# A change to a kernel

A Trainium2 kernel in raw Bass. Each change is traced through the code before it is run; then its result is given, and at the end why.

## The inputs

From the reference program:

~~~python
kernel_name = 'mk_gps_d1_gnn_r8_198a88'
~~~

The reference program's inputs, by name, type and shape:

~~~text
x: float32 [6250, 256]
src: int32 [206250]
dst: int32 [206250]
edge_attr_16: float32 [206250, 16]
L0_gnn_W1: float32 [256, 256]
L0_gnn_b1: float32 [256]
L0_gnn_W2: float32 [256, 256]
L0_gnn_b2: float32 [256]
L0_gnn_eps: float32 [1]
L0_mix_Wq: float32 [256, 256]
L0_mix_Wkv: float32 [512, 256]
L0_mix_Wproj: float32 [256, 256]
L0_mix_bproj: float32 [256]
L0_ffn_W_ih: float32 [1024, 256]
L0_ffn_W_hh: float32 [1024, 256]
L0_ffn_b_ih: float32 [1024]
L0_ffn_b_hh: float32 [1024]
L0_ffn_W_lin: float32 [2, 256]
L0_ffn_b_lin: float32 [2]
L0_ffn_fw_att: float32 [1, 256]
L0_ffn_bw_att: float32 [1, 256]
~~~

## The kernel

This version passes the check below. Parts that the changes do not touch are left out, as marked.

~~~python
from contextlib import ExitStack
import concourse.bass as bass
from concourse import mybir
F32 = mybir.dt.float32
BF16 = mybir.dt.bfloat16
I32 = mybir.dt.int32
ALU = mybir.AluOpType
ACT = mybir.ActivationFunctionType
AX = mybir.AxisListType.X
ds = bass.ds
P = 128
N, D = 6250, 256
E = 206250
TP = 125
NT = N // TP
BN = 250
NB = N // BN
EPS = 1e-5
XCH = 5
XT = NT // XCH
EB = 2048
EJ = EB // P
NS = -(-E // EB)
ETAIL = E - (NS - 1) * EB
WIN = 128
WSHIFT = 7
G4 = 4 * D
LS = 50
CH = N // LS
HC = 2 * CH
TOL2 = float(2.0 ** -16) ** 2
COUNT_FROM_ONE = ("m_mm", "pj_ps", "step_done", "pool_tick", "xt_A", "xt_agg", "pj_act", "h_v", "so_act", "k_v", "q_v",
                  "mix_st", "pass_mm", "pre_st0", "pre_st1", "hh_v")
BIG = 12800
def build(nc, a, out):
    x, src, dst = a["x"], a["src"], a["dst"]
    xn_d = nc.dram_tensor("xn_rows", (N + 1, D), F32).ap()
    mix_d = nc.dram_tensor("x_plus_mix", (NB, P, 2 * BN), F32).ap()
    pre_d = nc.dram_tensor("gates_of_x", (LS, P, 4 * HC), F32).ap()
    win_d = nc.dram_tensor("windows", (NS, 2), I32).ap()
    with ExitStack() as ctx:
        def sb(name, cols, dt=F32, parts=P):
            return ctx.enter_context(nc.sbuf_tensor(name, [parts, cols], dt))
        def sem(name):
            return ctx.enter_context(nc.semaphore(name))
# ... lines 46 to 56 left out
        hs = bufB[:, 0:(LS + 1) * HC].rearrange("p (t c j) -> p t c j", c=2, j=CH)
# ... lines 58 to 68 left out
        wihv, whhv = (w[:, :].rearrange("p (k o) -> p k o", k=2) for w in (wih, whh))
# ... lines 70 to 79 left out
        ones = sb("ones", P)
# ... lines 81 to 99 left out
        tick = sb("tick", 32)
        ctxb = sb("ctxb", 2 * P)[:, :].rearrange("p (a n) -> p a n", a=2)
        ksb = sb("ksb", 2 * P)[:, :].rearrange("p (a n) -> p a n", a=2)
        worst, good, flag = sb("worst", 1), sb("good", 1), sb("flag", 1, I32)
# ... lines 104 to 120 left out
        tg_c = [scr[:, 512 * v:512 * v + 2 * HC].rearrange("p (a n) -> p a n", a=2) for v in (0, 1)]
        s_if = scr[:, 1024:1024 + 2 * HC].rearrange("p (a n) -> p a n", a=2)
        s_o, th = scr[:, 1536:1536 + HC], scr[:, 1536 + HC:1536 + 2 * HC]
        prod = scr[:, 2048:2048 + 2 * HC].rearrange("p (a n) -> p a n", a=2)
        init_c = scr[:, 2560:2560 + HC].rearrange("p (c j) -> p c j", c=2)
        h_low = scr[:, 2816:2816 + HC].bitcast(BF16).rearrange("p (u c j) -> p u c j", u=2, c=2)
        pre_kept = [[w[:, 0:2 * HC].rearrange("p (g n) -> p g n", g=2) for w in pair] for pair in ((wq, wk), (wv, wp))]
        dif = src_buf[:, G4:G4 + 4 * (CH - 1)].bitcast(F32).rearrange("p (a j) -> p a j", a=4)
        lg0, gsel = [scr[:, v * BN:(v + 1) * BN] for v in range(2)], scr[:, 512:512 + BN]
        suf, res = part[2:4], part[4:6]
        outs = [w[0:TP, :].rearrange("p (t d) -> p t d", d=D) for w in (wq, wk)]
        psum = ctx.enter_context(nc.psum_tensor("psum", [P, 8, 512], F32))
        def half(t, m):
            return t[:, :, m * CH:(m + 1) * CH]
        def half_gates(u, m, pair):
            return psum[:, 4 * u + 2 * pair + m, 0:HC].rearrange("p (g j) -> p g j", g=2)
        def fill_to(u, pair):
            return psum[:, 4 * u + 2 * pair:4 * u + 2 * pair + 2, 0:HC].rearrange("p m (g j) -> p m g j", g=2)
        def bank(b, c=2, w=BN, parts=P):
            return psum[0:parts, b, 0:c * w].rearrange("p (c n) -> p c n", c=c)
        S = {n: sem(n) for n in (
            "ld_edges", "ld_w", "ld_w12", "ld_small", "ld_bias", "src_filled", "ident_ok", "const_ok", "const_v",
            "edge_v", "rel_ok", "win_st", "win_ok", "tr_ps", "tr_sb", "ln_v", "ln_std", "ln_r", "std_act", "eps_v", "xn_ok", "xn_st", "filled",
            "bias_v", "bias_mv", "agg_zero",
            "idx_ok", "pool_tick", "gat0", "gat1", "oh_ok", "pass_mm", "agg_v", "step_done",
            "xr_ld0", "xr_ld1", "xt_ps", "xt_agg", "xt_slot", "xt_A", "k_ps", "k_neg", "k_act", "q_neg", "k_v", "m_mm",
            "ctx_sb", "ctx_z", "ctx_ps", "ctx_v",
            "q_ps", "q_act", "q_v", "nd_ps", "nd_v", "pj_ps", "pj_act", "mix_st", "x2_ld0", "x2_ld1",
            "y1_ps", "y1_act", "mx_ld0", "mx_ld1", "y2_ps", "x1_v", "mean_ps", "xc_v", "sq_act", "var_ps", "var_v", "xs_v",
            "st_v", "g_mm", "i_mm", "f_mm", "o_mm", "si_act", "sf_act", "so_act", "prod_v", "c_v", "th_act", "h_v",
            "sw_d", "sw_v", "cnt_mm", "cnt_z", "flag_v", "w_low", "pre_mm", "kept_v", "pre_st0", "pre_st1", "pre_ld0", "pre_ld1",
            "hif_mm", "hgo_mm", "htg_act", "hc_v", "hth_act", "hh_v", "fill_a", "fill_d",
            "pe_swept", "lin_v", "lg_mm", "lg_act", "lg_g", "lg_v", "cum_v", "suf_act", "t_v", "out_mm", "out_act", "out_st0", "out_st1")}
        ld_x = [sem(f"ld_x{q}") for q in range(XCH)]
        groups = []
        for g in range(EJ // 4):
            groups.append(([dst_f[:, (4 * g + j) * P:(4 * g + j + 1) * P] for j in range(4)], NS,
                           relT[:, 4 * g:4 * g + 4, :], "edge"))
# ... lines 159 to 169 left out
        def gnn_schedule(e, step):
            with e.Fori(0, NT // 2) as i:
                for u in range(2):
                    step(2 * i + u, u, "tile", 2 * i + u)
            step(None, None, "context", None)
            with e.Fori(0, (NB - 1) // 2) as i:
                for v in range(2):
                    step(NT + 4 * i + 2 * v, 0, "block", 2 * i + v, v)
                    step(NT + 4 * i + 2 * v + 1, 1, None, None)
            step(NT + 2 * NB - 2, 0, "block", NB - 1, 0)
            for s in range(NT + 2 * NB - 1, NS):
                step(s, s % 2, None, None)
        GATE_ORDER = (2, 0, 1, 3)
        HALF_ORDER = (0, 1, 2, 3)
        def skewed(e, iteration, stages):
            first = stages + 1
            for i in range(first):
                iteration(i, i % 2)
            pairs = (NB - first) // 2
            with e.Fori(0, pairs) as r:
                for u in range(2):
                    iteration(first + 2 * r + u, (first + u) % 2, inner=True)
            for i in range(first + 2 * pairs, NB + stages - 1):
                iteration(i, i % 2)
# ... lines 194 to 222 left out
            def step(s, u, what, b, v=0):
                if what == "tile":
                    sp.wait_ge(S["m_mm"], 1 + b)
                    sp.dma_start(xr_s[u], xn_d[ds(b * TP, TP), :]).then_inc(S[f"xr_ld{u}"], 16)
                if what == "block":
                    sp.wait_ge(S["pj_ps"], 1 + b)
                    sp.dma_start(x2[v],
                                 x[ds(b * BN, BN), :].rearrange("(t p) d -> p t d", p=TP)).then_inc(S[f"x2_ld{v}"], 16)
                    sp.wait_ge(S["pj_act"], 1 + b + 1)
                    sp.dma_start(mix_d[ds(b, 1), :, :].rearrange("b p n -> p (b n)"),
                                 mixo[:, :]).then_inc(S["mix_st"], 16)
# ... lines 234 to 238 left out
            def tail(i, par, inner=False):
                if inner or i < NB:
                    if inner or i >= 2:
                        sp.wait_ge(S["x1_v"], 2 * (i - 1))
                    sp.dma_start(mixi[par], mix_d[ds(i, 1), :, :].rearrange("b p (c n) -> p (b c) n", c=2)).then_inc(S[f"mx_ld{par}"], 16)
# ... lines 244 to 254 left out
            def store(i, par):
                sp.wait_ge(S["out_act"], i + 1)
                sp.dma_start(out[ds(i * BN, BN), :].rearrange("(t p) d -> p t d", p=TP), outs[par]).then_inc(S[f"out_st{par}"], 16)
# ... lines 258 to 294 left out
            def step(s, u, what, b, v=0):
                if what == "context":
                    return
                first = isinstance(s, int) and s < 2
                if not first:
                    pool.wait_ge(S["step_done"], 1 + s)
                pool.wait_ge(S["pool_tick"], 1 + s)
                pool.tensor_copy(idx[:, u, :], srcT[:, :, ds(s, 1)].rearrange("p j s -> p (j s)")).then_inc(S["idx_ok"], 1)
                pool.wait_ge(S["idx_ok"], s + 1)
                pool.tensor_tensor(tick[0:1, 0:1], ones[0:1, 0:1], ones[0:1, 0:1], ALU.add
                                   ).then_inc(S["pool_tick"], 1)
                for j in range(EJ):
                    pool.indirect_dma_start(out=gath[:, u, j, :], out_offset=None, in_=xn_d,
                                            in_offset=bass.IndirectOffsetOnAxis(ap=idx[:, u, j:j + 1], axis=0)
                                            ).then_inc(S[f"gat{u}"], 16)
# ... lines 310 to 314 left out
        def _(pe):
# ... lines 316 to 440 left out
            def gate_bank(u, m):
                return psum[:, 4 * u + m // 2, (m % 2) * CH:(m % 2 + 1) * CH]
            def project(t, u):
                for g in GATE_ORDER:
                    mm(psum[:, 4 * u + g, 0:HC], bias24[:, :], sel24[:, g * HC:(g + 1) * HC],
                       start=True, stop=False, skip_group_check=True)
                    for m in (2 * g, 2 * g + 1):
                        for c in range(2):
                            last = mm(gate_bank(u, m), wihv[:, c, m * P:(m + 1) * P],
                                      ls_in[:, ds(t, 1), c, :].rearrange("p t j -> p (t j)"),
                                      start=False, stop=False, skip_group_check=True)
                    last.then_inc(S["pre_mm"], 1)
            def recur(weights, h, u, gates, done):
                for m in gates:
                    for c in range(2):
                        last = mm(gate_bank(u, m), weights[c][:, m * P:(m + 1) * P], h[c],
                                  start=False, stop=(c == 1), skip_group_check=True)
                last.then_inc(done, 1)
            def first_step(t, u):
                h = [h_low[:, u, c, :] for c in range(2)]
                pe.wait_ge(S["h_v"], 1 + t)
                pe.wait_ge(S["kept_v"], 4 * t + 1)
                recur(whb, h, u, (4, 5), S["g_mm"])
                pe.wait_ge(S["kept_v"], 4 * t + 2)
                recur(whb, h, u, (0, 1), S["i_mm"])
                pe.wait_ge(S["kept_v"], 4 * t + 3)
                recur(whb, h, u, (2, 3), S["f_mm"])
                pe.wait_ge(S["kept_v"], 4 * t + 4)
                recur(whb, h, u, (6, 7), S["o_mm"])
                pe.wait_ge(S["so_act"], 1 + t)
# ... lines 471 to 474 left out
                    first_step(2 * i + u, u)
                    project(2 * i + u + 1, 1 - u)
            first_step(LS - 2, 0)
            project(LS - 1, 1)
            first_step(LS - 1, 1)
            pe.wait_ge(S["st_v"], 7)
            def half_mm(u, m, gate, k, h):
                slot = {0: (1, 0), 1: (1, 1), 2: (0, 0), 3: (0, 1)}[gate]
                return mm(half_gates(u, m, slot[0])[:, slot[1], :], whhv[:, k, (2 * gate + m) * P:(2 * gate + m + 1) * P], h,
                          start=False, stop=(k == 1), skip_group_check=True)
            def time_step(done, t, u):
                h = [hs[:, ds(t, 1), c, :].rearrange("p t j -> p (t j)") for c in range(2)]
                pe.wait_ge(S["fill_a"], done + 1)
                pe.wait_ge(S["fill_d"], done + 1)
                pe.wait_ge(S["hh_v"], 2 * done + 1)
                for g in HALF_ORDER:
                    half_mm(u, 0, g, 0, h[0])
                for g in HALF_ORDER[0:2]:
                    half_mm(u, 1, g, 0, h[0])
                pe.wait_ge(S["hh_v"], 2 * done + 2)
                half_mm(u, 0, 0, 1, h[1])
                half_mm(u, 0, 1, 1, h[1]).then_inc(S["hif_mm"], 1)
                half_mm(u, 0, 2, 1, h[1])
                half_mm(u, 0, 3, 1, h[1]).then_inc(S["hgo_mm"], 1)
                for g in HALF_ORDER[2:4]:
                    half_mm(u, 1, g, 0, h[0])
                half_mm(u, 1, 0, 1, h[1])
                half_mm(u, 1, 1, 1, h[1]).then_inc(S["hif_mm"], 1)
                half_mm(u, 1, 2, 1, h[1])
                half_mm(u, 1, 3, 1, h[1]).then_inc(S["hgo_mm"], 1)
            k_r_, go = pe.alloc_register("pe_sweeps"), pe.alloc_register("pe_go")
            pe.reg_mov(k_r_, 0)
            pe.reg_mov(go, CH)
            with pe.While(lambda: pe.snap(go) > pe.snap(k_r_)):
                kv = pe.snap(k_r_)
                base = pe.snap(kv * LS)
                with pe.Fori(0, LS // 2) as i:
                    for u in range(2):
                        time_step(pe.snap(base + 2 * i + u), 2 * i + u, u)
                pe.wait_ge(S["sw_v"], kv + 1)
                pe.wait_ge(S["cnt_z"], kv + 1)
                mm(psum[0:1, 6, 400:401], good[:, :], ones[:, 0:1], start=False, stop=True,
                   skip_group_check=True).then_inc(S["cnt_mm"], 1)
                pe.wait_ge(S["flag_v"], kv + 1)
                pe.reg_add(k_r_, kv, 1)
                pe.reg_mov(go, pe.value_load(flag[0:1, 0:1], min_val=0, max_val=CH))
            mm(psum[0:1, 5, 0:1], ones[:, 0:1], ones[:, 0:1], start=True, stop=True).then_inc(S["pe_swept"], 1)
            pe.wait_ge(S["lin_v"], 1)
            def logits(i, par, first):
                if not first:
                    pe.wait_ge(S["lg_g"], i - 1)
                for l in range(2):
                    for k in range(2):
                        last = mm(psum[:, 6 + par, l * BN:(l + 1) * BN], lin_rep[:, 2 * l + k, :],
                                  hs[:, ds(2 * i + 1, 2), k, :], start=(k == 0), stop=(k == 1))
                last.then_inc(S["lg_mm"], 1)
# ... lines 531 to 536 left out
            def rows(i, par, first):
                pe.wait_ge(S["t_v"], 4 * i + 4)
                if not first:
                    pe.wait_ge(S["out_act"], i - 1)
                for t in range(2):
                    for c in range(2):
                        last = pe.transpose(psum[0:TP, par, t * D + c * P:t * D + (c + 1) * P],
                                            res[par][:, c, t * TP:(t + 1) * TP], ident[:, :])
                last.then_inc(S["out_mm"], 1)
# ... lines 546 to 552 left out
        def _(act):
            fn = act.activation
            act.wait_ge(S["eps_v"], 1)
            for n, (blocks, rows, to, kind) in enumerate(groups):
# ... lines 557 to 561 left out
                act.wait_ge(S["tr_ps"], n + 1)
                fn(to, psum[:, 4 + n % 4, :].rearrange("p (j n) -> p j n", j=4)[:, :, 0:rows], ACT.Copy).then_inc(S["tr_sb"], 1)
            act.wait_ge(S["ld_small"], 128)
            def elu_parts(e, r, z, negated, done, b):
                fn(e, z, ACT.Relu, scale=-1.0).then_inc(S[negated], 1)
                fn(r, z, ACT.Relu)
                act.wait_ge(S[negated], b + 1)
                fn(e, e, ACT.Exp, scale=-1.0).then_inc(S[done], 1)
            def step(s, u, what, b, v=0):
                if what == "tile":
                    act.wait_ge(S["xt_ps"], b + 1)
                    act.wait_ge(S["xt_agg"], 1 + b)
                    fn(xt_s[u], bank(2 + u, 2, TP), ACT.Copy).then_inc(S["xt_slot"], 1)
                    act.wait_ge(S["xt_slot"], b + 1)
                    fn(xnT[:, :, ds(b * TP, TP)], xt_s[u], ACT.Copy).then_inc(S["xt_A"], 1)
                    act.wait_ge(S["k_ps"], b + 1)
                    act.wait_ge(S["k_v"], 1 + b)
                    elu_parts(k_e, k_r, psum[0:TP, 4 + u, 0:D], "k_neg", "k_act", b)
                if what == "block":
                    act.wait_ge(S["q_ps"], b + 1)
                    act.wait_ge(S["q_v"], 1 + b)
                    elu_parts(part[0], part[1], bank(2), "q_neg", "q_act", b)
                    act.wait_ge(S["pj_ps"], 1 + b + 1)
                    act.wait_ge(S["mix_st"], 1 + b * 16)
                    for m in range(2):
                        last = fn(mixo[:, m * BN:(m + 1) * BN], bank(5)[:, m, :], ACT.Identity, bias=bpc[:, m:m + 1])
                    last.then_inc(S["pj_act"], 1)
            gnn_schedule(act, step)
            def tail(i, par, inner=False):
                ok = lambda s: inner or 0 <= i - s < NB
                if ok(0):
# ... lines 593 to 595 left out
                    for m in range(2):
                        fn(y1[par][:, m, :], bank(par)[:, m, :], ACT.Relu, bias=b1c[:, m:m + 1]).then_inc(S["y1_act"], 1)
                if ok(2):
                    b, q = i - 2, par
                    act.wait_ge(S["xc_v"], b + 1)
                    if inner or b >= 2:
                        act.wait_ge(S["var_ps"], b - 1)
                    fn(sq[q], xc[q], ACT.Square).then_inc(S["sq_act"], 1)
                if ok(3):
                    b, q = i - 3, 1 - par
                    act.wait_ge(S["var_ps"], b + 1)
                    if inner or b >= 2:
                        act.wait_ge(S["var_v"], b - 1)
                    fn(sd[q], psum[:, 6 + q, 0:BN], ACT.Sqrt, bias=eps_ln[:, :]).then_inc(S["std_act"], 1)
            skewed(act, tail, 4)
            act.wait_ge(S["st_v"], 4)
            def time_step(now, u):
                act.wait_ge(S["g_mm"], now)
                fn(tg_c[u][:, 0, :], psum[:, 4 * u + 2, 0:HC], ACT.Tanh)
                act.wait_ge(S["i_mm"], now)
                fn(s_if[:, 0, :], psum[:, 4 * u, 0:HC], ACT.Sigmoid).then_inc(S["si_act"], 1)
                act.wait_ge(S["f_mm"], now)
                fn(s_if[:, 1, :], psum[:, 4 * u + 1, 0:HC], ACT.Sigmoid).then_inc(S["sf_act"], 1)
                act.wait_ge(S["o_mm"], now)
                fn(s_o[:, :], psum[:, 4 * u + 3, 0:HC], ACT.Sigmoid).then_inc(S["so_act"], 1)
                act.wait_ge(S["c_v"], now)
                fn(th[:, :], tg_c[1 - u][:, 1, :], ACT.Tanh).then_inc(S["th_act"], 1)
            with act.Fori(0, LS // 2) as i:
                for u in range(2):
                    time_step(act.snap(2 * i + u + 1), u)
            for v in range(2):
                act.wait_ge(S[f"pre_st{v}"], 1 + 16 * (LS // 2 - 1))
            act.wait_ge(S["kept_v"], 4 * LS)
            def fill(u, gates):
                fn(fill_to(u, 0), gates[1].rearrange("p g (m j) -> p m g j", m=2), ACT.Copy).then_inc(S["fill_a"], 1)
            def half_gates_out(done, u, m):
                n = 2 * done + m + 1
                act.wait_ge(S["hif_mm"], n)
                fn(half(s_if, m), half_gates(u, m, 1), ACT.Sigmoid)
                act.wait_ge(S["hgo_mm"], n)
                fn(tg_c[u][:, 0, m * CH:(m + 1) * CH], half_gates(u, m, 0)[:, 0, :], ACT.Tanh).then_inc(S["htg_act"], 1)
                fn(s_o[:, m * CH:(m + 1) * CH], half_gates(u, m, 0)[:, 1, :], ACT.Sigmoid)
            def half_cell(done, u, m):
                act.wait_ge(S["hc_v"], 2 * done + m + 1)
                fn(th[:, m * CH:(m + 1) * CH], tg_c[1 - u][:, 1, m * CH:(m + 1) * CH], ACT.Tanh).then_inc(S["hth_act"], 1)
            def sweep_step(done, u):
                for m in range(2):
                    half_gates_out(done, u, m)
                    half_cell(done, u, m)
            def fetch(done, t, u):
                act.wait_ge(S["fill_a"], done + 1)
                act.wait_ge(S["fill_d"], done + 1)
                act.dma_start(pre_in[u].rearrange("p g n -> p (g n)"),
                              pre_d[ds(t + 2, 1), :, :].rearrange("t p n -> (t p) n")).then_inc(S[f"pre_ld{u}"], 16)
            kept = [[w[:, :, :] for w in pre_kept[v]] for v in range(2)]
# ... lines 651 to 655 left out
            with act.While(lambda: act.snap(go) > act.snap(k_r_)):
# ... lines 657 to 662 left out
                with act.Fori(0, LS // 2 - 2) as i:
                    for u in (1, 0):
                        t = 2 * i + 2 - u
                        done = act.snap(base + t)
                        fetch(done, t, u)
                        act.wait_ge(S[f"pre_ld{1 - u}"], 16 * (before + i) + 16)
                        act.wait_ge(S["hth_act"], 2 * done)
                        fill(1 - u, loaded[1 - u])
                        sweep_step(done, u)
                done = act.snap(base + LS - 3)
                fetch(done, LS - 3, 1)
                act.wait_ge(S["pre_ld0"], 16 * before + 16 * (LS // 2 - 1))
                act.wait_ge(S["hth_act"], 2 * done)
                fill(0, loaded[0])
                sweep_step(done, 1)
                done = act.snap(base + LS - 2)
                act.wait_ge(S["pre_ld1"], 16 * before + 16 * (LS // 2 - 1))
                act.wait_ge(S["hth_act"], 2 * done)
                fill(1, loaded[1])
                sweep_step(done, 0)
                done = act.snap(base + LS - 1)
                act.wait_ge(S["hth_act"], 2 * done)
                fill(0, kept[0])
                sweep_step(done, 1)
                act.wait_ge(S["flag_v"], kv + 1)
                act.reg_add(k_r_, kv, 1)
                act.reg_mov(go, act.value_load(flag[0:1, 0:1], min_val=0, max_val=CH))
            def logits(i, par, first):
                act.wait_ge(S["lg_mm"], i + 1)
                if not first:
                    act.wait_ge(S["lg_g"], i - 1)
                fn(lg0[par], psum[:, 6 + par, 0:BN], ACT.Identity, bias=blc[:, 0:1]).then_inc(S["lg_act"], 1)
            logits(0, 0, True)
            logits(1, 1, True)
# ... lines 697 to 701 left out
            def suffix(i, par):
                if not isinstance(i, int) or i >= 2:
                    act.wait_ge(S["t_v"], 4 * i - 4)
                for c in range(2):
                    last = fn(suf[par][:, c, :], cum[:, c, ds(i * BN + 1, BN)], ACT.Identity, bias=tbw[:, c:c + 1],
                              scale=nbw[:, c:c + 1])
                last.then_inc(S["suf_act"], 1)
            def rows_out(i, par):
                act.wait_ge(S["out_mm"], i + 1)
                if not isinstance(i, int) or i >= 2:
                    act.wait_ge(S[f"out_st{par}"], 8 * (i - par))
                fn(outs[par], psum[0:TP, par, :].rearrange("p (t d) -> p t d", t=2), ACT.Copy).then_inc(S["out_act"], 1)
            suffix(0, 0)
            for i in (1, 2):
# ... lines 716 to 721 left out
            rows_out(NB - 1, (NB - 1) % 2)
        @block.vector
        def _(dve):
            tt, ts, stt = dve.tensor_tensor, dve.tensor_scalar, dve.scalar_tensor_tensor
            dve.memset(eps_ln[:, :], EPS).then_inc(S["eps_v"], 1)
            for c, n in enumerate(COUNT_FROM_ONE, 8):
                dve.memset(tick[0:1, c:c + 1], 0.0).then_inc(S[n], 2 if n == "hh_v" else 1)
            dve.memset(src_i[96:NS, :], N).then_inc(S["src_filled"], 1)
            dve.memset(ident[:, :], 0.0).then_inc(S["filled"], 1)
            dve.memset(sel24[0:8, :], 0.0).then_inc(S["filled"], 1)
            dve.memset(ones[:, :], 1.0)
            dve.memset(zrow, 0.0).then_inc(S["filled"], 1)
            dve.wait_ge(S["ld_edges"], 80)
# ... lines 735 to 739 left out
            dve.tensor_copy(win_i[0:NS, 0:1], mn[0:NS, :]).then_inc(S["edge_v"], 1)
            tt(win_i[0:NS, 2:3], mx[0:NS, :], mn[0:NS, :], ALU.subtract).then_inc(S["edge_v"], 1)
            dve.wait_ge(S["edge_v"], 4)
            ts(win_i[0:NS, 3:4], win_i[0:NS, 2:3], WSHIFT, None, ALU.arith_shift_right).then_inc(S["edge_v"], 1)
            ts(dst_f, dst_f, mn[0:NS, 0:1], None, ALU.subtract).then_inc(S["rel_ok"], 1)
            dve.wait_ge(S["edge_v"], 5)
            ts(win_i[0:NS, 1:2], win_i[0:NS, 3:4], 1.0, None, ALU.add).then_inc(S["edge_v"], 1)
            dve.tensor_copy(src_f, src_i).then_inc(S["rel_ok"], 1)
            def row_stats(q):
                dve.wait_ge(ld_x[q], 16)
                for t in range(XT):
                    last = dve.bn_stats(stats[0:TP, 6 * t:6 * t + 6], x_rows[:, q * XT + t, :])
                last.then_inc(S["ln_v"], 1)
                dve.wait_ge(S["ln_v"], 2 * q + 1)
                for t in range(XT):
                    last = dve.bn_aggr(mv[q % 2][0:TP, 2 * t:2 * t + 2], stats[0:TP, 6 * t:6 * t + 6])
                last.then_inc(S["ln_v"], 1)
                dve.wait_ge(S["ln_v"], 2 * q + 2)
            def row_norm(q):
                dve.wait_ge(S["ln_std"], q + 1)
                dve.reciprocal(rstd[q % 2][0:TP, :], rstd[q % 2][0:TP, :]).then_inc(S["ln_r"], 1)
                dve.wait_ge(S["ln_r"], q + 1)
                for t in range(XT):
                    last = ts(x_rows[:, q * XT + t, :], x_rows[:, q * XT + t, :], mv[q % 2][0:TP, 2 * t:2 * t + 1],
                              rstd[q % 2][0:TP, t:t + 1], ALU.subtract, ALU.mult)
                last.then_inc(S["xn_ok"], 1)
                dve.wait_ge(S["xn_ok"], q + 1)
# ... lines 767 to 798 left out
            def step(s, u, what, b, v=0):
                if what == "context":
                    dve.wait_ge(S["m_mm"], 1 + NT)
                    dve.tensor_copy(MT[:, :], psum[:, 6, :]).then_inc(S["ctx_sb"], 1)
                    dve.tensor_copy(ksum[:, :], psum[:, 7, 0:D]).then_inc(S["ctx_sb"], 1)
                    dve.memset(ctxb[:, :, :], 0.0).then_inc(S["ctx_z"], 1)
                    dve.memset(ksb[:, :, :], 0.0).then_inc(S["ctx_z"], 1)
                    dve.wait_ge(S["ctx_z"], 2)
                    dve.wait_ge(S["ctx_ps"], 1)
                    for h in range(2):
                        for g in range(4):
                            q = slice(32 * g, 32 * g + 32)
                            dve.tensor_copy(ctxb[q, h, q], psum[q, 2, h * P + 32 * g:h * P + 32 * g + 32])
                            last = dve.tensor_copy(ksb[q, h, q], psum[q, 3, h * P + 32 * g:h * P + 32 * g + 32])
                    last.then_inc(S["ctx_v"], 1)
                    return
                base = dve.value_load(win_row[0:1, ds(s * 2, 1)], min_val=0, max_val=N - 1)
                n = dve.value_load(win_row[0:1, ds(s * 2 + 1, 1)], min_val=1, max_val=NT)
                p0 = dve.snap(passes)
                with dve.Fori(0, n) as k:
                    dve.wait_ge(S["pass_mm"], 1 + p0 + k)
                    stt(onehot, relT[:, :, ds(s, 1)].broadcast_to([P, EJ, WIN]), pass_off[:, ds(k, 1)],
                        iota_f[:, :].unsqueeze(1).broadcast_to([P, EJ, WIN]), ALU.subtract, ALU.is_equal).then_inc(S["oh_ok"], 1)
                    dve.wait_ge(S["pass_mm"], 1 + p0 + k + 1)
                    at = nc.s_assert_within(base + k * WIN, 0, N - 1,
                                            skip_runtime_bounds_check_because="it is at most the largest of dst")
                    w = agg[:, :, ds(at, WIN)]
                    tt(w, psum[:, 0, 0:2 * WIN].rearrange("p (c w) -> p c w", c=2), w, ALU.add).then_inc(S["agg_v"], 1)
                    dve.wait_ge(S["agg_v"], p0 + k + 1)
                dve.reg_add(passes, p0, n)
                dve.wait_ge(S["step_done"], 1 + s + 1)
                dve.memset(tick[0:1, 2:3], 0.0).then_inc(S["step_done"], 1)
                if what == "tile":
                    dve.wait_ge(S["xt_slot"], b + 1)
                    w = agg[:, :, ds(b * TP, TP)]
                    stt(w, xt_s[u], eps1, w, ALU.mult, ALU.add).then_inc(S["xt_agg"], 1)
                    dve.wait_ge(S["k_act"], b + 1)
                    tt(k_s[u], k_e, k_r, ALU.add).then_inc(S["k_v"], 1)
                    dve.wait_ge(S["xt_agg"], 1 + b + 2)
                if what == "block":
                    dve.wait_ge(S["q_act"], b + 1)
                    dve.wait_ge(S["mix_st"], 1 + b * 16)
                    tt(part[2], part[0], part[1], ALU.add).then_inc(S["q_v"], 1)
                    dve.wait_ge(S["nd_ps"], b + 1)
                    ts(rec, bank(4), 1e-6, None, ALU.max).then_inc(S["nd_v"], 1)
                    dve.wait_ge(S["nd_v"], 3 * b + 1)
                    dve.reciprocal(rec, rec).then_inc(S["nd_v"], 1)
                    dve.wait_ge(S["nd_v"], 3 * b + 2)
                    tt(part[3], bank(3), rec, ALU.mult).then_inc(S["nd_v"], 1)
# ... lines 848 to 880 left out
            dve.wait_ge(S["y1_ps"], NB)
            dve.memset(hs[:, 0, :, :], 0.0).then_inc(S["st_v"], 1)
            dve.wait_ge(S["xs_v"], NB)
            dve.wait_ge(S["var_ps"], NB)
            dve.wait_ge(S["var_ps"], NB)
            dve.memset(init_c[:, :, :], 0.0).then_inc(S["st_v"], 1)
            dve.memset(tg_c[0][:, 1, :], 0.0).then_inc(S["st_v"], 1)
            dve.memset(h_low[:, 0, :, :], 0.0).then_inc(S["st_v"], 1)
            dve.wait_ge(S["st_v"], 4)
            def time_step(now, u, h, gate_o, tanh_c):
                dve.wait_ge(S["si_act"], now)
                tt(prod[:, 0, :], s_if[:, 0, :], tg_c[u][:, 0, :], ALU.mult)
                dve.wait_ge(S["sf_act"], now)
                tt(prod[:, 1, :], s_if[:, 1, :], tg_c[u][:, 1, :], ALU.mult).then_inc(S["prod_v"], 1)
                dve.wait_ge(S["prod_v"], now)
                tt(tg_c[1 - u][:, 1, :], prod[:, 0, :], prod[:, 1, :], ALU.add).then_inc(S["c_v"], 1)
                dve.wait_ge(S["th_act"], now)
                tt(h, gate_o, tanh_c, ALU.mult).then_inc(S["h_v"], 1)
            def keep(t, u, to):
                for j, g in enumerate(GATE_ORDER):
                    dve.wait_ge(S["pre_mm"], 4 * t + j + 1)
                    dve.tensor_copy(to[g], psum[:, 4 * u + g, 0:HC]).then_inc(S["kept_v"], 1)
            def first_step(t, u):
                time_step(t + 1, u, h_low[:, 1 - u, :, :].rearrange("p c j -> p (c j)"), s_o[:, :], th[:, :])
# ... lines 905 to 914 left out
            with dve.Fori(2, LS // 2) as i:
                for v in range(2):
                    dve.wait_ge(S[f"pre_st{v}"], 1 + 16 * (i - 1))
                    keep(2 * i + v, v, to_store[v])
                    first_step(2 * i + v, v)
            dve.wait_ge(S["h_v"], 1 + LS)
            cN = tg_c[0][:, 1, :].rearrange("p (c j) -> p c j", c=2)
            dve.tensor_copy(init_c[:, :, 1:CH], cN[:, :, 0:CH - 1]).then_inc(S["st_v"], 1)
            dve.tensor_copy(hs[:, 0, :, 1:CH], h_low[:, 0, :, 0:CH - 1]).then_inc(S["st_v"], 1)
            dve.wait_ge(S["st_v"], 6)
            dve.tensor_copy(cN, init_c[:, :, :]).then_inc(S["st_v"], 1)
            dve.wait_ge(S["st_v"], 7)
            for v in range(2):
                dve.wait_ge(S[f"pre_st{v}"], 1 + 16 * (LS // 2 - 1))
            def fill(u, gates):
                dve.tensor_copy(fill_to(u, 1), gates[0].rearrange("p g (m j) -> p m g j", m=2)).then_inc(S["fill_d"], 1)
            def half_step(done, t, u, m):
                n = 2 * done + m + 1
                cut = slice(m * CH, (m + 1) * CH)
                dve.wait_ge(S["htg_act"], n)
                tt(half(prod, m), half(s_if, m), half(tg_c[u], m), ALU.mult).then_inc(S["prod_v"], 1)
                dve.wait_ge(S["prod_v"], LS + n)
                tt(tg_c[1 - u][:, 1, cut], prod[:, 0, cut], prod[:, 1, cut], ALU.add).then_inc(S["hc_v"], 1)
                dve.wait_ge(S["hth_act"], n)
                tt(hs[:, ds(t + 1, 1), m, :].rearrange("p t j -> p (t j)"), s_o[:, cut], th[:, cut], ALU.mult).then_inc(S["hh_v"], 1)
            def sweep_step(done, t, u):
                half_step(done, t, u, 0)
                half_step(done, t, u, 1)
            kept = [[w[:, :, :] for w in pre_kept[v]] for v in range(2)]
            loaded = [[pre_in[v][:, 0:2, :], pre_in[v][:, 2:4, :]] for v in range(2)]
            fill(0, kept[0])
            dve.memset(psum[0:1, 6, 400:401], 0.0).then_inc(S["cnt_z"], 1)
            k_r_, go = dve.alloc_register("dve_sweeps"), dve.alloc_register("dve_go")
            dve.reg_mov(k_r_, 0)
            dve.reg_mov(go, CH)
            with dve.While(lambda: dve.snap(go) > dve.snap(k_r_)):
                kv = dve.snap(k_r_)
                base = dve.snap(kv * LS)
# ... lines 953 to 957 left out
                        t = 2 * i + 2 - u
                        dve.wait_ge(S[f"pre_ld{1 - u}"], 16 * (before + i) + 16)
                        fill(1 - u, loaded[1 - u])
                        sweep_step(dve.snap(base + t), t, u)
                fill(0, kept[0])
                sweep_step(dve.snap(base + LS - 1), LS - 1, 1)
                dve.wait_ge(S["hh_v"], 2 * base + (2 + 2 * LS))
                cN = tg_c[0][:, 1, :].rearrange("p (c j) -> p c j", c=2)
                tt(dif[:, 0:2, :], hs[:, LS, :, 0:CH - 1], hs[:, 0, :, 1:CH], ALU.subtract)
                tt(dif[:, 2:4, :], cN[:, :, 0:CH - 1], init_c[:, :, 1:CH], ALU.subtract).then_inc(S["sw_d"], 1)
                dve.wait_ge(S["sw_d"], kv * 6 + 1)
                tt(dif[:, :, :], dif[:, :, :], dif[:, :, :], ALU.mult).then_inc(S["sw_d"], 1)
                dve.tensor_copy(init_c[:, :, 1:CH], cN[:, :, 0:CH - 1]).then_inc(S["sw_d"], 1)
                dve.tensor_copy(hs[:, 0, :, 1:CH], hs[:, LS, :, 0:CH - 1]).then_inc(S["sw_d"], 1)
                dve.wait_ge(S["sw_d"], kv * 6 + 4)
                dve.tensor_reduce(worst[:, :], dif[:, :, :].rearrange("p a j -> p (a j)"), AX, ALU.max).then_inc(S["sw_d"], 1)
                dve.tensor_copy(cN, init_c[:, :, :]).then_inc(S["sw_d"], 1)
                dve.wait_ge(S["sw_d"], kv * 6 + 6)
                ts(good[:, :], worst[:, :], TOL2, None, ALU.is_le).then_inc(S["sw_v"], 1)
                dve.wait_ge(S["cnt_mm"], kv + 1)
                ts(flag[0:1, :], psum[0:1, 6, 400:401], P - 0.5, float(CH), ALU.is_lt, ALU.mult).then_inc(S["flag_v"], 1)
                dve.wait_ge(S["flag_v"], kv + 1)
                dve.memset(psum[0:1, 6, 400:401], 0.0).then_inc(S["cnt_z"], 1)
                dve.reg_add(k_r_, kv, 1)
                dve.reg_mov(go, dve.value_load(flag[0:1, 0:1], min_val=0, max_val=CH))
            dve.wait_ge(S["pe_swept"], 1)
            dve.tensor_copy(lin_rep, lin_c[:, :].unsqueeze(2).broadcast_to([P, 4, P])).then_inc(S["lin_v"], 1)
            dve.memset(cum[:, :, 0:1], 0.0).then_inc(S["cum_v"], 1)
            def gate(i, par, first):
                dve.wait_ge(S["lg_act"], i + 1)
                stt(gsel[:, :], psum[:, 6 + par, BN:2 * BN], blc[:, 1:2], lg0[par], ALU.add, ALU.is_gt).then_inc(S["lg_g"], 1)
                dve.wait_ge(S["lg_g"], i + 1)
                for c in range(2):
                    last = tt(cum[:, c, 1:N + 1].rearrange("p (j t) -> p t j", t=LS)[:, ds(2 * i, 2), :],
                              hs[:, ds(2 * i + 1, 2), c, :], gsel[:, :].rearrange("p (t j) -> p t j", t=2), ALU.mult)
                last.then_inc(S["lg_v"], 1)
                dve.wait_ge(S["lg_v"], i + 1)
# ... lines 995 to 998 left out
            for c in range(2):
                dve.tensor_tensor_scan(cum[:, c, 1:N + 1], ones[:, 0:1].broadcast_to([P, N]), cum[:, c, 1:N + 1], 0.0,
                                       ALU.mult, ALU.add).then_inc(S["cum_v"], 1)
            dve.wait_ge(S["cum_v"], 3)
            for c in range(2):
                ts(tbw[:, c:c + 1], cum[:, c, N:N + 1], bwc[:, c:c + 1], None, ALU.mult).then_inc(S["cum_v"], 1)
            def results(i, par, first):
                if not first:
# ... lines 1007 to 1013 left out
                for c in range(2):
                    stt(res[par][:, c, :], cum[:, c, ds(i * BN, BN)], fwc[:, c:c + 1], res[par][:, c, :],
                        ALU.mult, ALU.add).then_inc(S["t_v"], 1)
                dve.wait_ge(S["t_v"], 4 * i + 3)
                dve.wait_ge(S["suf_act"], i + 1)
                tt(res[par], res[par], suf[par], ALU.add).then_inc(S["t_v"], 1)
            results(0, 0, True)
            results(1, 1, True)
# ... lines 1022 to 1025 left out
_INS = ["x", "src", "dst", "L0_gnn_W1", "L0_gnn_b1", "L0_gnn_W2", "L0_gnn_b2", "L0_gnn_eps",
        "L0_mix_Wq", "L0_mix_Wkv", "L0_mix_Wproj", "L0_mix_bproj", "L0_ffn_W_ih", "L0_ffn_W_hh", "L0_ffn_b_ih",
        "L0_ffn_b_hh", "L0_ffn_W_lin", "L0_ffn_b_lin", "L0_ffn_fw_att", "L0_ffn_bw_att"]
def kernel(**inputs):
# ... lines 1030 to 1035 left out
    for name in _INS:
        v = _np.ascontiguousarray(inputs[name])
        arrays[f"in_{name}_dram"] = v
        aps[name] = nc.dram_tensor(f"in_{name}_dram", v.shape, _mybir.dt.from_np(v.dtype), kind="ExternalInput").ap()
    out = nc.dram_tensor("out_0_dram", (N, D), _mybir.dt.float32, kind="ExternalOutput").ap()
# ... lines 1041 to 1044 left out
~~~

## The check

Each version is built for the chip and then run in the instruction-level simulator with its race detector on. The run must end, and the outputs must be finite and agree with the reference within bounds. A version can fail by a data race, a semaphore race, a deadlock, NaN or inf, wrong values, a read of memory that it has not written, or a refusal by the build. The simulator fills memory that was never written with NaN and refuses most reads of bytes that still belong to an earlier tile.

## Change 1, to the kernel above

~~~diff
--- before.py
+++ after.py
@@ -30,7 +30,7 @@
 HC = 2 * CH
 TOL2 = float(2.0 ** -16) ** 2
 COUNT_FROM_ONE = ("m_mm", "pj_ps", "step_done", "pool_tick", "xt_A", "xt_agg", "pj_act", "h_v", "so_act", "k_v", "q_v",
-                  "mix_st", "pass_mm", "pre_st0", "pre_st1", "hh_v")
+                  "mix_st", "pass_mm", "pre_st0", "pre_st1")
 BIG = 12800
 def build(nc, a, out):
     x, src, dst = a["x"], a["src"], a["dst"]
@@ -130,12 +130,8 @@
         suf, res = part[2:4], part[4:6]
         outs = [w[0:TP, :].rearrange("p (t d) -> p t d", d=D) for w in (wq, wk)]
         psum = ctx.enter_context(nc.psum_tensor("psum", [P, 8, 512], F32))
-        def half(t, m):
-            return t[:, :, m * CH:(m + 1) * CH]
-        def half_gates(u, m, pair):
-            return psum[:, 4 * u + 2 * pair + m, 0:HC].rearrange("p (g j) -> p g j", g=2)
         def fill_to(u, pair):
-            return psum[:, 4 * u + 2 * pair:4 * u + 2 * pair + 2, 0:HC].rearrange("p m (g j) -> p m g j", g=2)
+            return psum[:, 4 * u + 2 - 2 * pair:4 * u + 4 - 2 * pair, 0:HC]
         def bank(b, c=2, w=BN, parts=P):
             return psum[0:parts, b, 0:c * w].rearrange("p (c n) -> p c n", c=c)
         S = {n: sem(n) for n in (
@@ -149,7 +145,7 @@
             "y1_ps", "y1_act", "mx_ld0", "mx_ld1", "y2_ps", "x1_v", "mean_ps", "xc_v", "sq_act", "var_ps", "var_v", "xs_v",
             "st_v", "g_mm", "i_mm", "f_mm", "o_mm", "si_act", "sf_act", "so_act", "prod_v", "c_v", "th_act", "h_v",
             "sw_d", "sw_v", "cnt_mm", "cnt_z", "flag_v", "w_low", "pre_mm", "kept_v", "pre_st0", "pre_st1", "pre_ld0", "pre_ld1",
-            "hif_mm", "hgo_mm", "htg_act", "hc_v", "hth_act", "hh_v", "fill_a", "fill_d",
+            "fill_a", "fill_d",
             "pe_swept", "lin_v", "lg_mm", "lg_act", "lg_g", "lg_v", "cum_v", "suf_act", "t_v", "out_mm", "out_act", "out_st0", "out_st1")}
         ld_x = [sem(f"ld_x{q}") for q in range(XCH)]
         groups = []
@@ -180,7 +176,6 @@
             for s in range(NT + 2 * NB - 1, NS):
                 step(s, s % 2, None, None)
         GATE_ORDER = (2, 0, 1, 3)
-        HALF_ORDER = (0, 1, 2, 3)
         def skewed(e, iteration, stages):
             first = stages + 1
             for i in range(first):
@@ -478,36 +473,22 @@
             project(LS - 1, 1)
             first_step(LS - 1, 1)
             pe.wait_ge(S["st_v"], 7)
-            def half_mm(u, m, gate, k, h):
-                slot = {0: (1, 0), 1: (1, 1), 2: (0, 0), 3: (0, 1)}[gate]
-                return mm(half_gates(u, m, slot[0])[:, slot[1], :], whhv[:, k, (2 * gate + m) * P:(2 * gate + m + 1) * P], h,
-                          start=False, stop=(k == 1), skip_group_check=True)
             def time_step(done, t, u):
                 h = [hs[:, ds(t, 1), c, :].rearrange("p t j -> p (t j)") for c in range(2)]
-                pe.wait_ge(S["fill_a"], done + 1)
-                pe.wait_ge(S["fill_d"], done + 1)
-                pe.wait_ge(S["hh_v"], 2 * done + 1)
-                for g in HALF_ORDER:
-                    half_mm(u, 0, g, 0, h[0])
-                for g in HALF_ORDER[0:2]:
-                    half_mm(u, 1, g, 0, h[0])
-                pe.wait_ge(S["hh_v"], 2 * done + 2)
-                half_mm(u, 0, 0, 1, h[1])
-                half_mm(u, 0, 1, 1, h[1]).then_inc(S["hif_mm"], 1)
-                half_mm(u, 0, 2, 1, h[1])
-                half_mm(u, 0, 3, 1, h[1]).then_inc(S["hgo_mm"], 1)
-                for g in HALF_ORDER[2:4]:
-                    half_mm(u, 1, g, 0, h[0])
-                half_mm(u, 1, 0, 1, h[1])
-                half_mm(u, 1, 1, 1, h[1]).then_inc(S["hif_mm"], 1)
-                half_mm(u, 1, 2, 1, h[1])
-                half_mm(u, 1, 3, 1, h[1]).then_inc(S["hgo_mm"], 1)
+                weights = [whhv[:, c, :] for c in range(2)]
+                pe.wait_ge(S["fill_a"], done - (LS - 1))
+                pe.wait_ge(S["fill_d"], done - (LS - 1))
+                pe.wait_ge(S["h_v"], 1 + done)
+                recur(weights, h, u, (4, 5), S["g_mm"])
+                recur(weights, h, u, (0, 1), S["i_mm"])
+                recur(weights, h, u, (2, 3), S["f_mm"])
+                recur(weights, h, u, (6, 7), S["o_mm"])
             k_r_, go = pe.alloc_register("pe_sweeps"), pe.alloc_register("pe_go")
             pe.reg_mov(k_r_, 0)
             pe.reg_mov(go, CH)
             with pe.While(lambda: pe.snap(go) > pe.snap(k_r_)):
                 kv = pe.snap(k_r_)
-                base = pe.snap(kv * LS)
+                base = pe.snap(kv * LS + LS)
                 with pe.Fori(0, LS // 2) as i:
                     for u in range(2):
                         time_step(pe.snap(base + 2 * i + u), 2 * i + u, u)
@@ -627,21 +608,9 @@
                 act.wait_ge(S[f"pre_st{v}"], 1 + 16 * (LS // 2 - 1))
             act.wait_ge(S["kept_v"], 4 * LS)
             def fill(u, gates):
-                fn(fill_to(u, 0), gates[1].rearrange("p g (m j) -> p m g j", m=2), ACT.Copy).then_inc(S["fill_a"], 1)
-            def half_gates_out(done, u, m):
-                n = 2 * done + m + 1
-                act.wait_ge(S["hif_mm"], n)
-                fn(half(s_if, m), half_gates(u, m, 1), ACT.Sigmoid)
-                act.wait_ge(S["hgo_mm"], n)
-                fn(tg_c[u][:, 0, m * CH:(m + 1) * CH], half_gates(u, m, 0)[:, 0, :], ACT.Tanh).then_inc(S["htg_act"], 1)
-                fn(s_o[:, m * CH:(m + 1) * CH], half_gates(u, m, 0)[:, 1, :], ACT.Sigmoid)
-            def half_cell(done, u, m):
-                act.wait_ge(S["hc_v"], 2 * done + m + 1)
-                fn(th[:, m * CH:(m + 1) * CH], tg_c[1 - u][:, 1, m * CH:(m + 1) * CH], ACT.Tanh).then_inc(S["hth_act"], 1)
+                fn(fill_to(u, 0), gates[1], ACT.Copy).then_inc(S["fill_a"], 1)
             def sweep_step(done, u):
-                for m in range(2):
-                    half_gates_out(done, u, m)
-                    half_cell(done, u, m)
+                time_step(LS + 1 + done, u)
             def fetch(done, t, u):
                 act.wait_ge(S["fill_a"], done + 1)
                 act.wait_ge(S["fill_d"], done + 1)
@@ -666,22 +635,22 @@
                         done = act.snap(base + t)
                         fetch(done, t, u)
                         act.wait_ge(S[f"pre_ld{1 - u}"], 16 * (before + i) + 16)
-                        act.wait_ge(S["hth_act"], 2 * done)
+                        act.wait_ge(S["th_act"], LS + done)
                         fill(1 - u, loaded[1 - u])
                         sweep_step(done, u)
                 done = act.snap(base + LS - 3)
                 fetch(done, LS - 3, 1)
                 act.wait_ge(S["pre_ld0"], 16 * before + 16 * (LS // 2 - 1))
-                act.wait_ge(S["hth_act"], 2 * done)
+                act.wait_ge(S["th_act"], LS + done)
                 fill(0, loaded[0])
                 sweep_step(done, 1)
                 done = act.snap(base + LS - 2)
                 act.wait_ge(S["pre_ld1"], 16 * before + 16 * (LS // 2 - 1))
-                act.wait_ge(S["hth_act"], 2 * done)
+                act.wait_ge(S["th_act"], LS + done)
                 fill(1, loaded[1])
                 sweep_step(done, 0)
                 done = act.snap(base + LS - 1)
-                act.wait_ge(S["hth_act"], 2 * done)
+                act.wait_ge(S["th_act"], LS + done)
                 fill(0, kept[0])
                 sweep_step(done, 1)
                 act.wait_ge(S["flag_v"], kv + 1)
@@ -725,7 +694,7 @@
             tt, ts, stt = dve.tensor_tensor, dve.tensor_scalar, dve.scalar_tensor_tensor
             dve.memset(eps_ln[:, :], EPS).then_inc(S["eps_v"], 1)
             for c, n in enumerate(COUNT_FROM_ONE, 8):
-                dve.memset(tick[0:1, c:c + 1], 0.0).then_inc(S[n], 2 if n == "hh_v" else 1)
+                dve.memset(tick[0:1, c:c + 1], 0.0).then_inc(S[n], 1)
             dve.memset(src_i[96:NS, :], N).then_inc(S["src_filled"], 1)
             dve.memset(ident[:, :], 0.0).then_inc(S["filled"], 1)
             dve.memset(sel24[0:8, :], 0.0).then_inc(S["filled"], 1)
@@ -927,19 +896,9 @@
             for v in range(2):
                 dve.wait_ge(S[f"pre_st{v}"], 1 + 16 * (LS // 2 - 1))
             def fill(u, gates):
-                dve.tensor_copy(fill_to(u, 1), gates[0].rearrange("p g (m j) -> p m g j", m=2)).then_inc(S["fill_d"], 1)
-            def half_step(done, t, u, m):
-                n = 2 * done + m + 1
-                cut = slice(m * CH, (m + 1) * CH)
-                dve.wait_ge(S["htg_act"], n)
-                tt(half(prod, m), half(s_if, m), half(tg_c[u], m), ALU.mult).then_inc(S["prod_v"], 1)
-                dve.wait_ge(S["prod_v"], LS + n)
-                tt(tg_c[1 - u][:, 1, cut], prod[:, 0, cut], prod[:, 1, cut], ALU.add).then_inc(S["hc_v"], 1)
-                dve.wait_ge(S["hth_act"], n)
-                tt(hs[:, ds(t + 1, 1), m, :].rearrange("p t j -> p (t j)"), s_o[:, cut], th[:, cut], ALU.mult).then_inc(S["hh_v"], 1)
+                dve.tensor_copy(fill_to(u, 1), gates[0]).then_inc(S["fill_d"], 1)
             def sweep_step(done, t, u):
-                half_step(done, t, u, 0)
-                half_step(done, t, u, 1)
+                time_step(LS + 1 + done, u, hs[:, ds(t + 1, 1), :, :].rearrange("p t c j -> p (t c j)"), s_o[:, :], th[:, :])
             kept = [[w[:, :, :] for w in pre_kept[v]] for v in range(2)]
             loaded = [[pre_in[v][:, 0:2, :], pre_in[v][:, 2:4, :]] for v in range(2)]
             fill(0, kept[0])
@@ -961,7 +920,7 @@
                         sweep_step(dve.snap(base + t), t, u)
                 fill(0, kept[0])
                 sweep_step(dve.snap(base + LS - 1), LS - 1, 1)
-                dve.wait_ge(S["hh_v"], 2 * base + (2 + 2 * LS))
+                dve.wait_ge(S["h_v"], 1 + base + 2 * LS)
                 cN = tg_c[0][:, 1, :].rearrange("p (c j) -> p c j", c=2)
                 tt(dif[:, 0:2, :], hs[:, LS, :, 0:CH - 1], hs[:, 0, :, 1:CH], ALU.subtract)
                 tt(dif[:, 2:4, :], cN[:, :, 0:CH - 1], init_c[:, :, 1:CH], ALU.subtract).then_inc(S["sw_d"], 1)
~~~

### Trace

1. Hunks in order.
- `COUNT_FROM_ONE` loses `hh_v`.
- `half` and `half_gates` go. `fill_to(u, pair)` becomes banks 4u+2-2·pair and the next one, columns 0:HC (HC=250).
- Six `h*` semaphores and `HALF_ORDER` go.
- PE `time_step` uses `recur`, with h_v, g_mm, i_mm, f_mm and o_mm; `base` gains LS.
- ACT `fill` and `sweep_step` change, and the waits on hth_act become `th_act >= LS + done`.
- The `tick` memset increment becomes 1.
- DVE `fill` and `sweep_step` change, and the final wait moves to h_v.

2. Do the gates land where they are read? ACT calls `fill_to(u, 0)` with `gates[1]`: banks 4u+2 and 4u+3. DVE calls `fill_to(u, 1)` with `gates[0]`: banks 4u and 4u+1. `recur` goes through `gate_bank(u, m)`: m=4,5 is bank 4u+2 (g), 0,1 is 4u (i), 2,3 is 4u+1 (f), 6,7 is 4u+3 (o). ACT's `time_step` applies Tanh to 4u+2 and Sigmoid to the other three. `loaded` splits into 0:2 and 2:4, each [P, 2, 250], and the destination is [P, 2, 250]. The fill of the kept tensors is partly unseen, but `gates[0]` served i and f before too, since slots (1,0) and (1,1) held gates 0 and 1. The layout agrees.

3. Are the weights and shapes right? `weights[c]` is `whhv[:, c, :]`, sliced at m·P, and gate·2+half equals m. h[c] is [P, 125]. DVE writes `hs[:, ds(t + 1, 1), :, :]` flattened to 250 columns, matching `s_o` and `th`. All operands are FP32 in SBUF or 4-byte PSUM writes, which are legal.

4. Counts, sweep 0, t=0. The first phase leaves g_mm, i_mm, f_mm, o_mm, si_act, sf_act, prod_v, c_v and th_act at 50. h_v is 51 because it starts from one. PE has done=50 and waits for fill_a and fill_d at 50-49=1, and h_v at 51. These are met by the first fills and the last first-phase step. `recur` takes the four matmul semaphores to 51. ACT and DVE use now=50+1+0=51. DVE takes prod_v to 51, c_v to 51 and h_v to 52.
t=1: PE has done=51, needs fills at 2 and h_v at 52. Correct.
Middle, t=25: PE needs fills at 26 and h_v at 76; 51+25=76.
Last, t=49: now=100, h_v becomes 101. DVE's final wait is 1+0+100=101.
Sweep 1, t=0: PE base=100, fills 51, h_v 101; each sweep adds 50 fills. The counts close with no cycle.

5. so_act starts at one; does anything in the sweep wait on it? Neither PE's new `time_step` nor DVE's waits on it. Is `s_o` ready for DVE? `th_act` comes after the `s_o` Sigmoid on ACT, whose queue is strict FIFO, as the Trainium skill's PSUM page says. DVE reads `s_o` after `th_act`, so that is covered.

6. Can a fill meet a reader of its bank? At t=1, u=1, DVE fills banks 0 and 1, which ACT read at t=0. DVE's t=0 step waited for si_act, sf_act and th_act at 51. ACT's fill of banks 2 and 3 follows its own reads by its wait for th_act at 51. PE's next use of u=0 waits for both fills. Before the loop, `act.wait_ge(S["kept_v"], 4 * LS)` orders ACT behind DVE's copies out of PSUM. The g, i, f, o sequence puts PE on another bank while ACT reads the one signalled.

7. Does the accumulator hold? `project` opened each bank with start=True and set bits over columns 0:250, and no later start=True touches those banks before `pe_swept`. A start=False matmul therefore adds onto filled data, as needed.

8. WAR on SBUF: `th`, `s_if` and `prod` at step n+1 are written after a matmul that waited for h_v from step n, which follows DVE's last reads. `pre_in[u]` is refetched after fill_a and fill_d reach done+1, i.e. after the fill for step `done`. The `hs[:, 0]` update between sweeps precedes flag_v, which PE waits for.

9. The convergence cell is `psum[0:1, 6, 400:401]`, outside columns 0:250 but in bank 6. Who else is in bank 6? Formerly ACT filled 4u+0,1, i.e. banks 4 and 5 for u=1, while DVE itself filled 6 and 7. Now ACT fills banks 6 and 7 for u=1. DVE's memsets of the cell are:
`fill(0, kept[0])` then `dve.memset(psum[0:1, 6, 400:401], 0.0).then_inc(S["cnt_z"], 1)` before the loop, and the same memset after `dve.wait_ge(S["flag_v"], kv + 1)`.

10. What orders ACT's fill of u=1 with them? Only PE waits for cnt_z, and only at the sweep's end. ACT leaves a sweep on `act.wait_ge(S["flag_v"], kv + 1)`, while DVE's memset is issued after that same flag_v. ACT's step t=0 is in left-out lines; its loop begins at t=1 with `fill(0, ...)`, so the fill of u=1 must come in step 0. The diff rewrites every printed `hth_act` wait and none in those lines, and `hth_act` no longer exists, so no such wait is there. `fetch` would wait for fill_d at base+1, and that fill precedes the memset on DVE. The printed code shows no edge from cnt_z to ACT.

11. Could PE or DVE waits imply one? h_v at 52 comes after the memset, and ACT could inherit it by i_mm at t=1, but the bank-6 fill is ahead of that. So ACT's write of bank 6, partitions 0 to 127, and DVE's write of bank 6, partition 0, are concurrent on paper. The Trainium skill's PSUM page counts two engines on one bank and quadrant as a collision even at disjoint columns. Bytes are disjoint, so a detector that asks for overlapping bytes or actual overlap in time could stay silent. In later sweeps ACT's register load delays its fill; in sweep 0 only a DMA issue, if it is there, separates them.

12. Other uses of the cell: PE's count matmul waits for sw_v and cnt_z, after ACT's reads of bank 6 at t=49. DVE's read waits for cnt_mm. Both are ordered.

13. Weighing: arithmetic, layout, counts and SBUF hazards close. The one open place is ACT's fill of bank 6 against DVE's memset of the count cell, made by swapping which banks ACT fills. It is met first in sweep 0. The forecast is a PSUM bank conflict, with doubt because the ACT step 0 lines are unseen and the bytes are disjoint.

Verdict before the run: it fails with a data race (chance of passing: 42 in 100).

### Result

The version failed with a data race.

~~~text
PsumBankConflict: PSUM bank conflict (core 0): Activation WRITE(psum) and the earlier DVE WRITE(psum) both use PSUM bank 6, partitions 0-31, and nothing orders them: the earlier instruction is DVE instruction #1283 and engine Activation is only synchronized with DVE instructions through #1282.
Prior Instruction I-4286 : DVE Memset out=[dt.float32@psum_set+3472:[[4096, 1], [1, 1]]] mode=Const constant=0  update:S[cnt_z]++1
Current Instruction I-2690 : ACT Activation out=[dt.float32@psum_set+3072:[[4096, 128], [512, 2], [1, 250]]] in=[dt.float32@wp_set:[[512, 128], [1, 500]], 0, 1, 0] func=ActivationFunctionType.Copy  update:S[fill_a]++1
~~~

## Trying a fix

Steps 9 to 11 found it: Activation's fill from `wp_set` starts in bank 6, and DVE #1283, the `cnt_z` memset, is one past the covered #1282. The repair returns the count cell to a DVE-filled bank; bank 5 would meet PE's `pe_swept` matmul, so bank 4.

~~~diff
--- before.py
+++ after.py
@@ -495,5 +495,5 @@
                 pe.wait_ge(S["sw_v"], kv + 1)
                 pe.wait_ge(S["cnt_z"], kv + 1)
-                mm(psum[0:1, 6, 400:401], good[:, :], ones[:, 0:1], start=False, stop=True,
+                mm(psum[0:1, 4, 400:401], good[:, :], ones[:, 0:1], start=False, stop=True,
                    skip_group_check=True).then_inc(S["cnt_mm"], 1)
                 pe.wait_ge(S["flag_v"], kv + 1)
@@ -903,5 +903,5 @@
             loaded = [[pre_in[v][:, 0:2, :], pre_in[v][:, 2:4, :]] for v in range(2)]
             fill(0, kept[0])
-            dve.memset(psum[0:1, 6, 400:401], 0.0).then_inc(S["cnt_z"], 1)
+            dve.memset(psum[0:1, 4, 400:401], 0.0).then_inc(S["cnt_z"], 1)
             k_r_, go = dve.alloc_register("dve_sweeps"), dve.alloc_register("dve_go")
             dve.reg_mov(k_r_, 0)
@@ -935,7 +935,7 @@
                 ts(good[:, :], worst[:, :], TOL2, None, ALU.is_le).then_inc(S["sw_v"], 1)
                 dve.wait_ge(S["cnt_mm"], kv + 1)
-                ts(flag[0:1, :], psum[0:1, 6, 400:401], P - 0.5, float(CH), ALU.is_lt, ALU.mult).then_inc(S["flag_v"], 1)
+                ts(flag[0:1, :], psum[0:1, 4, 400:401], P - 0.5, float(CH), ALU.is_lt, ALU.mult).then_inc(S["flag_v"], 1)
                 dve.wait_ge(S["flag_v"], kv + 1)
-                dve.memset(psum[0:1, 6, 400:401], 0.0).then_inc(S["cnt_z"], 1)
+                dve.memset(psum[0:1, 4, 400:401], 0.0).then_inc(S["cnt_z"], 1)
                 dve.reg_add(k_r_, kv, 1)
                 dve.reg_mov(go, dve.value_load(flag[0:1, 0:1], min_val=0, max_val=CH))
~~~

Both memsets now share bank 4 with DVE's own u=1 fill. PE reaches bank 4 at t=1 only after `fill_d`, which follows the memset on DVE; ACT reads it after `i_mm`. Column 400 lies outside 0:250, and zero is a safe seed whether the count matmul adds or overwrites. After the loop, `lin_v` orders PE behind the last memset. The remaining risk is another conflict in the left-out step 0 lines, which seems small. Chance of passing: 88 in 100.

The patched version passed the check.

The pass confirms that bank 4 removes the reported conflict; the patched version was not run on a chip. It cures the fault without a new wait and keeps the whole change. That the `fill_d` for t=1 follows the memset rests on left-out DVE lines. "`lin_v` orders PE behind the last memset" holds for the logits; the `pe_swept` matmul comes before that wait, but in bank 5.

## Why change 1 failed

The deciding rule, from the message and the skill's PSUM page, is per bank and quadrant: disjoint columns do not help. Before the change, DVE itself filled the cell's bank for u=1, so fill and memset came from one engine, not two. On a chip no wait orders the two writes either, and the page reports error 1004 and mostly dropped writes when such accesses overlap; harm is possible there, not run.

The trace in hindsight. The forecast was right, and for the right cause. Steps 9 to 11 decided it. Recounted, the fills (1, 51), `h_v` (51, 101) and `now` (51, 100) in step 4 hold. The result settles step 11's doubt, "a detector that asks for overlapping bytes": the checker goes by bank and partitions. It also supports step 10's inference, resting on left-out lines, that ACT fills u=1 there: the message names `wp` as source. The patched version passes with the cell moved and the new counts as they were, which fits step 13's view that the bank swap was the one open place.

To carry over. When a change swaps which engine fills which PSUM banks, list every small cell kept in the unused columns of those banks, and check that each access by another engine to the same bank and quadrant is ordered, one way or the other, against every access to the cell.
